# A change to a kernel

A Trainium2 kernel in raw Bass for eight cores. Each change is traced through the code before it is run; then its result is given, and at the end why.

## The reference

~~~python
import numpy as np
import jax
import jax.numpy as jnp
def _softmax(x, axis=-1):
    return jax.nn.softmax(x, axis=axis)
def _gelu(x):
    return jax.nn.gelu(x, approximate=True)
def _silu(x):
    return jax.nn.silu(x)
def _sigmoid(x):
    return jax.nn.sigmoid(x)
def _layernorm(x, axis=-1, eps=1e-5):
    m = jnp.mean(x, axis=axis, keepdims=True)
    v = jnp.var(x, axis=axis, keepdims=True)
    return (x - m) / jnp.sqrt(v + eps)
def _scatter_add(tgt, idx, src, axis=0):
    return tgt.at[idx].add(src)
def _segment_sum(src, seg, n):
    return jax.ops.segment_sum(src, seg, n)
kernel_name = 'mk_adj_resnorm_d1_adj_128_955b45'
def setup_inputs(seed: int = 0):
    np.random.seed(seed)
    _w = jnp.asarray
    def _rec_inputs():
        import jax
        import jax.numpy as jnp
        _gk = jax.random.key(seed)
        x = -0.000929 + 1 * jax.random.normal(jax.random.fold_in(_gk, 1), (8192, 128), jnp.float32)
        _w = (1.0 + jnp.arange(8192, dtype=jnp.float32)) ** -0.5
        _w = _w / _w.mean()
        _pij = jnp.clip(0.000976562 * _w[:, None] * _w[None, :], 0.0, 1.0)
        _a = jax.random.uniform(jax.random.fold_in(_gk, 2), (8192, 8192)) < _pij
        adj = _a.astype(jnp.int32)
        return x, adj
    x, adj = _rec_inputs()
    def _L0_gnn_setup():
        import jax, jax.numpy as jnp
        import numpy as np
        NEG_INF = -1000000000.0
        key = jax.random.key(seed)
        k1, k2, k3, k4 = jax.random.split(key, 4)
        N, Fin, Fout = (8192, 128, 128)
        h = jax.random.normal(k1, (N, Fin), dtype=jnp.float32)
        adj = jax.random.randint(k2, (N, N), 0, 2, dtype=jnp.int32)
        W = jax.random.normal(k3, (Fin, Fout), dtype=jnp.float32) * (1.0 / np.sqrt(Fin))
        a = jax.random.normal(k4, (2 * Fout,), dtype=jnp.float32) * (1.0 / np.sqrt(2 * Fout))
        return {'h': h, 'adj': adj, 'W': W, 'a': a}
    _L0_gnn_all = _L0_gnn_setup()
    _L0_gnn_in = {k: v for k, v in _L0_gnn_all.items() if k in ('W', 'a', )}
    del _L0_gnn_all
    return {
        "x": x,
        "adj": adj,
        "L0_gnn_W": _L0_gnn_in["W"],
        "L0_gnn_a": _L0_gnn_in["a"],
    }
def reference(x, adj, L0_gnn_W, L0_gnn_a):
    import jax
    import jax.numpy as jnp
    def _L0_gnn_ref(h, adj, W, a):
        import jax, jax.numpy as jnp
        import numpy as np
        NEG_INF = -1000000000.0
        Fout = W.shape[1]
        Wh = h @ W
        a1, a2 = (a[:Fout], a[Fout:])
        s_key = Wh @ a1
        s_qry = Wh @ a2
        e = jax.nn.leaky_relu(s_qry[:, None] + s_key[None, :], negative_slope=0.2)
        scores = jnp.where(adj > 0, e, jnp.float32(NEG_INF))
        attention = jax.nn.softmax(scores, axis=1)
        h_prime = attention @ Wh
        return jax.nn.elu(h_prime)
    x = _layernorm(x + _L0_gnn_ref(x, adj, L0_gnn_W, L0_gnn_a), axis=-1)
    return x
_drawn_inputs = setup_inputs
def setup_inputs(seed=0):
    import zlib
    import numpy as np
    out = dict(_drawn_inputs(seed))
    spreads = {}
    factors = {}
    for name, (base, spread) in spreads.items():
        noise = np.random.default_rng([zlib.crc32(name.encode()), seed]).standard_normal(out[name].shape)
        drawn = base * np.exp(spread * noise) if base else spread * noise
        out[name] = jnp.asarray(drawn.astype(out[name].dtype))
    for name, factor in factors.items():
        out[name] = (out[name] * factor).astype(out[name].dtype)
    return out
~~~

## The kernel

This version passes the check below.

~~~python
from contextlib import ExitStack
import concourse.bass as bass
from concourse import mybir
CORES = 8
P = 128
N = 8192
D = 128
E = D + 1
NQ = N // CORES
HQ = NQ // 2
T = NQ // P
NB = N // P
CHUNKS = [T, 8, 12, 12, 12, 12]
START = [sum(CHUNKS[:c]) for c in range(len(CHUNKS))]
END = [START[c] + CHUNKS[c] for c in range(len(CHUNKS))]
NC = len(CHUNKS)
BIG = max(CHUNKS[1:])
X_PIECES = [(0, 0, 4, -1), (0, 4, 8, -1), (1, 0, 4, 6), (1, 4, 8, 7)]
X_PIECES += [(2, 4 * k, 4 * k + 4, 9 + 2 * k) for k in range(3)]
X_PIECES += [(c, 4 * k, 4 * k + 4, START[c] - 10 + 2 * k) for c in range(3, NC) for k in range(3)]
X_FIRST = {START[c] + lo: k for k, (c, lo, hi, before) in enumerate(X_PIECES)}
X_COUNT = [sum(piece[0] <= c for piece in X_PIECES) for c in range(NC)]
DOT_SLOTS = 8
EXP_LAG = 1
MERGE_LAG = 6
ADJ_SLOTS = 12
MASK_SLOTS = 8
W_SLOTS = 14
HALVED = [0, 1, NB - 1]
TAIL = 8
UNITS = [(0, 3), (3, 5), (5, 7), (7, 8)]
NU = len(UNITS)
STORE_ORDER = [0, 1, 2, 3]
TRANSPOSE_LAG = 4
PROJECT_LAG = {3: 8, 2: 8, 1: 7}
WARM = (5, 3, 7)
SLOPE = 0.8
OPEN = 2.0 ** 96
FLOOR = -82.0
LIMIT = 2.0 ** 95
EPS = 1e-5
TINY = 2.0 ** -100
SCORE_AFTER = {5: [2, 3]}
SCORE_AFTER.update({X_PIECES[k][3]: [k] for k in range(X_COUNT[1], len(X_PIECES))})
ARGS_AFTER = {6: 1}
ARGS_AFTER.update({X_PIECES[X_COUNT[c] - 1][3] + 1: c for c in range(2, NC)})
MERGE_AFTER = {END[c] + MERGE_LAG - 1: c for c in range(1, NC - 1)}
def build(nc, x, xT, adjT, W, WTa, out):
    F32, BF16, I32 = mybir.dt.float32, mybir.dt.bfloat16, mybir.dt.int32
    ALU, ACT, AX = mybir.AluOpType, mybir.ActivationFunctionType, mybir.AxisListType
    ctx = ExitStack()
    with ctx:
        def sb(name, shape, dt=F32):
            return ctx.enter_context(nc.sbuf_tensor(name, shape, dt))
        def sem(name):
            return ctx.enter_context(nc.semaphore(name))
        ident = sb("ident", [P, P])
        ones = sb("ones", [P, P])
        over_n = sb("over_n", [P, P])
        minus_half = sb("minus_half", [P, 3])
        wa_t = sb("wa_t", [P, D + 2])
        w_in = sb("w_in", [P, D])
        k_key = sb("k_key", [P, D])
        k_qry = sb("k_qry", [P, P])
        s_t = sb("s_t", [P, T, P])
        xq_t = s_t[:, :, :].rearrange("p t q -> p (t q)")
        xs = [sb("x_own", [P, T, D])] + [sb(f"x_ring{i}", [P, BIG, D]) for i in range(2)]
        zs = [sb("z_own", [P, T, E])] + [sb(f"z_ring{i}", [P, BIG, E]) for i in range(2)]
        xk = [xs[0 if c == 0 else 1 + c % 2] for c in range(NC)]
        z = [zs[0 if c == 0 else 1 + c % 2] for c in range(NC)]
        dot = sb("dot", [P, DOT_SLOTS, D])
        sk = sb("sk", [P, NB])
        sk_max = sb("sk_max", [P, NC])
        kmax = sb("kmax", [P, NC])
        g_bias = sb("g_bias", [P, 1])
        b_arg = sb("b_arg", [P, NB])
        u_arg = sb("u_arg", [P, NB])
        f_arg = sb("f_arg", [P, NC])
        u = sb("u", [P, NB])
        f = sb("f", [P, NC])
        r = sb("r", [P, NQ])
        adj = sb("adj", [P, ADJ_SLOTS, NQ], I32)
        mask = sb("mask", [P, MASK_SLOTS, NQ], BF16)
        wts = sb("wts", [P, W_SLOTS, NQ])
        x_acc = sb("x_acc", [P, 4, D])
        x_sum = sb("x_sum", [P, D])
        x_mean = sb("x_mean", [P, E])
        x_less1 = sb("x_less1", [P, T, D])
        merged = sb("merged", [P, T, E])
        s = sb("s", [P, T, E])
        rden = sb("rden", [P, T])
        h_scaled = sb("h_scaled", [P, T, D])
        e = sb("exp_h", [P, T, D])
        o = e
        y = sb("y", [P, T, D])
        stats = sb("stats", [P, T, 6])
        mean_var = sb("mean_var", [P, T, 2])
        var_eps = sb("var_eps", [P, T])
        rstd = sb("rstd", [P, T])
        shift = sb("shift", [P, T])
        acc_a = ctx.enter_context(nc.psum_tensor("acc_a", [P, 4, 512], F32))
        acc_b = ctx.enter_context(nc.psum_tensor("acc_b", [P, 3, 512], F32))
        spare = ctx.enter_context(nc.psum_tensor("spare", [P, 512], F32))
        in_a = [(NC - 1 - c) % 2 == 0 for c in range(NC)]
        warm_ps = (acc_a if in_a[0] else acc_b)[:, 0, 0:P]
        k_qry_ps = (acc_a if in_a[0] else acc_b)[:, 2, 0:P]
        sq_ps = [(acc_a if in_a[1] else acc_b)[:, half, :] for half in range(2)]
        k_key_ps = spare[:, 0:D]
        x_mean_ps = spare[:, 0:D]
        st_ps = [acc_b[:, i, 0:3 * P].rearrange("p (t d) -> p t d", d=P) for i in range(2)]
        h_ps = [bank[:, 0:3 * D].rearrange("p (t d) -> p t d", d=D) for bank in (acc_b[:, 2, :], spare)]
        def place(c, t):
            if in_a[c]:
                return next((n, t - lo) for n, (lo, hi) in enumerate(UNITS) if lo <= t < hi)
            return t // 3, t % 3
        def acc(c, t):
            bank, k = place(c, t)
            return (acc_a if in_a[c] else acc_b)[:, bank, k * E:(k + 1) * E]
        def chunk_of(i):
            return next(c for c in range(NC) if i < END[c])
        def parts_of(c):
            flat = merged[:, :, :].rearrange("p t e -> p (t e)")
            six = flat[:, 0:6 * E].rearrange("p (k n) -> p k n", k=2)
            four = flat[:, 3 * E:7 * E].rearrange("p (k n) -> p k n", k=2)
            if in_a[c]:
                return [(flat[:, 0:3 * E], acc_a[:, 0, 0:3 * E]), (four, acc_a[:, 1:3, 0:2 * E]),
                        (flat[:, 7 * E:8 * E], acc_a[:, 3, 0:E])]
            return [(six, acc_b[:, 0:2, 0:3 * E]), (flat[:, 6 * E:8 * E], acc_b[:, 2, 0:2 * E])]
        s_wa = sem("wT_and_a_loaded")
        s_w = sem("w_loaded")
        s_xq = [sem(f"xT_half{half}_loaded") for half in range(2)]
        s_x = [sem(f"x_piece{k}_loaded") for k in range(len(X_PIECES))]
        s_adj = [sem(f"adj_loaded{i}") for i in range(ADJ_SLOTS)]
        s_ones = sem("ones_ready")
        s_const = sem("constants_ready")
        s_kk = sem("k_key_in_psum")
        s_kq = sem("k_qry_in_psum")
        s_kqc = sem("k_qry_copied")
        s_sq = sem("query_scores_in_psum")
        s_dots = sem("chunks_scored")
        s_sk = sem("key_blocks_scored")
        s_kmax = sem("kmax_ready")
        s_g = sem("g_bias_ready")
        s_arg = sem("exponents_ready")
        s_bu = sem("b_u_f_ready")
        s_re = sem("r_exponentials_ready")
        s_r = sem("r_ready")
        s_z = sem("pieces_of_z_ready")
        s_xa = sem("chunks_of_x_summed")
        s_mask_half = sem("first_halves_of_masks_ready")
        s_mask = sem("masks_ready")
        s_wts_half = sem("first_halves_of_weight_blocks_ready")
        s_wts = sem("weight_blocks_ready")
        s_used = sem("weight_blocks_used")
        s_merge = sem("chunks_merged")
        s_xs = sem("x_sum_ready")
        s_xl = sem("x_less1_ready")
        s_xm = sem("x_mean_in_psum")
        s_xt = sem("x_mean_ready")
        s_base = sem("earlier_sums_ready")
        s_acc = sem("units_summed")
        s_s = sem("units_of_sums_ready")
        s_stp = sem("transposed_sums_in_psum")
        s_st = sem("transposed_sums_copied")
        s_h = sem("h_in_psum")
        s_pos = sem("positive_parts_ready")
        s_rd = sem("rden_ready")
        s_hc = sem("h_scaled")
        s_exp = sem("exp_ready")
        s_y = sem("y_ready")
        s_stats = sem("statistics_ready")
        s_var = sem("variances_ready")
        s_rstd = sem("rstd_ready")
        s_shift = sem("shifts_of_large_units_ready")
        s_o = [sem(f"out_of_unit{n}_ready") for n in range(NU)]
        s_out = sem("out_stored")
        s_dve = sem("vector_steps")
        s_pool = sem("gpsimd_steps")
        block = ctx.enter_context(nc.Block())
        @block.sync
        def _(sp):
            sp.dma_start(wa_t[:, :], WTa).then_inc(s_wa, 16)
            def load_x(k):
                c, lo, hi, _ = X_PIECES[k]
                if c >= 3:
                    sp.wait_ge(s_dots, c - 1)
                    sp.wait_ge(s_z, X_COUNT[c - 2])
                    sp.wait_ge(s_xa, c - 1)
                rows = x[START[c] * P:END[c] * P, :].rearrange("(p b) d -> p b d", p=P)
                sp.dma_start(xk[c][:, lo:hi, :], rows[:, lo:hi, :]).then_inc(s_x[k], 16)
            load_x(0)
            load_x(1)
            for half in range(2):
                q = slice(half * HQ, half * HQ + HQ)
                sp.dma_start(xq_t[:, q], xT[:, q]).then_inc(s_xq[half], 16)
            for i in range(NB):
                for k, (_, _, _, before) in enumerate(X_PIECES):
                    if before == i:
                        load_x(k)
                if i == NB // 2:
                    sp.dma_start(w_in[:, :], W).then_inc(s_w, 16)
                if i == ADJ_SLOTS:
                    sp.wait_ge(s_wts, 1)
                if i >= ADJ_SLOTS:
                    sp.wait_ge(s_mask, i - ADJ_SLOTS + 1)
                sp.dma_start(adj[:, i % ADJ_SLOTS, :], adjT[i, :, :]).then_inc(s_adj[i % ADJ_SLOTS], 16)
            rows = out.rearrange("(p t) d -> p t d", t=T)
            for n, (lo, hi) in sorted(enumerate(UNITS), key=lambda unit: STORE_ORDER.index(unit[0])):
                sp.wait_ge(s_o[n], 1)
                sp.dma_start(rows[:, lo:hi, :], o[:, lo:hi, :]).then_inc(s_out, 16)
            sp.wait_ge(s_out, 16 * NU)
        @block.gpsimd
        def _(pool):
            steps = [0]
            def after(ins):
                steps[0] += 1
                ins.then_inc(s_pool, 1)
                pool.wait_ge(s_pool, steps[0])
            after(nc.gpsimd.memset(ident[:, :], 0.0))
            nc.gpsimd.affine_select(out=ident[:, :], in_=ident[:, :], compare_op=ALU.not_equal, fill=1.0, base=0,
                                    pattern=[[-1, P]], channel_multiplier=1).then_inc(s_const, 1)
            nc.gpsimd.memset(over_n[:, :], 1.0 / N)
            nc.gpsimd.memset(x_acc[:, :, :], 0.0)
            nc.gpsimd.memset(x_mean[:, D:E], TINY)
            nc.gpsimd.memset(minus_half[:, :], -0.5).then_inc(s_const, 1)
            pool.wait_ge(s_const, 2)
            def sum_x(c):
                for lo in range(0, CHUNKS[c], 4):
                    add = nc.gpsimd.tensor_tensor(x_acc[:, :, :], x_acc[:, :, :], xk[c][:, lo:lo + 4, :], ALU.add)
                    if lo + 4 < CHUNKS[c]:
                        after(add)
                add.then_inc(s_xa, 1)
                pool.wait_ge(s_xa, c + 1)
            for c in range(NC):
                pool.wait_ge(s_dots, c + 1)
                nc.gpsimd.partition_all_reduce(kmax[:, c:c + 1], sk_max[:, c:c + 1], P,
                                               bass.bass_isa.ReduceOp.max).then_inc(s_kmax, 1)
                pool.wait_ge(s_bu, c + 1)
                for k in range(X_COUNT[c - 1] if c else 0, X_COUNT[c]):
                    _, lo, hi, _ = X_PIECES[k]
                    pool.wait_ge(s_x[k], 16)
                    nc.gpsimd.tensor_tensor(z[c][:, lo:hi, 0:D], xk[c][:, lo:hi, :],
                                            z[c][:, lo:hi, D:E].to_broadcast([P, hi - lo, D]), ALU.mult).then_inc(s_z, 1)
                sum_x(c)
            after(nc.gpsimd.tensor_tensor(x_acc[:, 0:2, :], x_acc[:, 0:2, :], x_acc[:, 2:4, :], ALU.add))
            nc.gpsimd.tensor_tensor(x_sum[:, :], x_acc[:, 0, :], x_acc[:, 1, :], ALU.add).then_inc(s_xs, 1)
            nc.gpsimd.tensor_scalar(x_less1[:, :, :], xk[0][:, :, :], -1.0, None, ALU.add).then_inc(s_xl, 1)
            for n, (lo, hi) in enumerate(UNITS):
                pool.wait_ge(s_var, n + 1)
                nc.gpsimd.tensor_tensor(rstd[:, lo:hi], var_eps[:, lo:hi], minus_half[:, 0:hi - lo], ALU.pow)\
                    .then_inc(s_rstd, 1)
        @block.scalar
        def _(act):
            act.wait_ge(s_ones, 1)
            nc.scalar.activation(f[:, 0:1], ones[:, 0:1], ACT.Exp)
            act.wait_ge(s_kq, 1)
            nc.scalar.activation(k_qry[:, :], k_qry_ps, ACT.Copy).then_inc(s_kqc, 1)
            def masks(i, lo=0, hi=NQ):
                act.wait_ge(s_adj[i % ADJ_SLOTS], 16 * (i // ADJ_SLOTS) + 16)
                if i >= MASK_SLOTS:
                    act.wait_ge(s_wts, i - MASK_SLOTS + 1)
                return nc.scalar.activation(mask[:, i % MASK_SLOTS, lo:hi], adj[:, i % ADJ_SLOTS, lo:hi],
                                            ACT.Relu, scale=OPEN)
            def exponentials(c):
                n, cols = CHUNKS[c], slice(START[c], END[c])
                act.wait_ge(s_arg, c + 1)
                if c >= 3:
                    act.wait_ge(s_used, END[c - 2])
                nc.scalar.activation(u[:, cols], u_arg[:, cols], ACT.Exp, scale=-SLOPE)
                if c >= 1:
                    nc.scalar.activation(f[:, c:c + 1], f_arg[:, c:c + 1], ACT.Exp)
                nc.scalar.activation(z[c][:, 0:n, D], b_arg[:, cols], ACT.Exp).then_inc(s_bu, 1)
            for half in range(2):
                q = slice(half * HQ, half * HQ + HQ)
                act.wait_ge(s_sq, half + 1)
                act.wait_ge(s_g, 1)
                nc.scalar.activation(r[:, q], sq_ps[half], ACT.Exp, scale=SLOPE, bias=g_bias[:, :]).then_inc(s_re, 1)
                if half == 0:
                    exponentials(0)
                else:
                    masks(0, HQ, NQ).then_inc(s_mask, 1)
            for i in range(1, NB):
                if i in HALVED:
                    masks(i, 0, HQ).then_inc(s_mask_half, 1)
                    masks(i, HQ, NQ).then_inc(s_mask, 1)
                else:
                    masks(i).then_inc(s_mask, 1)
                if i - EXP_LAG in ARGS_AFTER:
                    exponentials(ARGS_AFTER[i - EXP_LAG])
                if i == END[0] + MERGE_LAG - 1:
                    act.wait_ge(s_used, END[0])
                    for m, sums in parts_of(0):
                        last = nc.scalar.activation(m, sums, ACT.Copy)
                    last.then_inc(s_merge, 1)
            def copy_transposed(n):
                lo, hi = UNITS[n]
                act.wait_ge(s_stp, n + 1)
                nc.scalar.activation(s_t[:, lo:hi, :], st_ps[n % 2][:, 0:hi - lo, :], ACT.Copy).then_inc(s_st, 1)
            def exp_h(n):
                lo, hi = UNITS[n]
                act.wait_ge(s_hc, n + 1)
                nc.scalar.activation(e[:, lo:hi, :], h_scaled[:, lo:hi, :], ACT.Exp).then_inc(s_exp, 1)
            def normalise_unit(n):
                lo, hi = UNITS[n]
                act.wait_ge(s_shift, n + 1)
                for t in range(lo, hi):
                    last = nc.scalar.activation(o[:, t, :], y[:, t, :], ACT.Identity, scale=rstd[:, t:t + 1],
                                                bias=shift[:, t:t + 1])
                last.then_inc(s_o[n], 1)
            copy_transposed(0)
            exp_h(0)
            copy_transposed(1)
            exp_h(1)
            normalise_unit(0)
            copy_transposed(2)
            copy_transposed(3)
            exp_h(2)
            exp_h(3)
            normalise_unit(1)
        @block.vector
        def _(dve):
            steps = [0]
            def after(ins):
                steps[0] += 1
                ins.then_inc(s_dve, 1)
                dve.wait_ge(s_dve, steps[0])
            nc.vector.memset(ones[:, :], 1.0).then_inc(s_ones, 1)
            dve.wait_ge(s_kk, 1)
            after(nc.vector.tensor_copy(k_key[:, :], k_key_ps))
            def score(k):
                c, lo, hi, _ = X_PIECES[k]
                dve.wait_ge(s_x[k], 16)
                for j in range(START[c] + lo, START[c] + hi):
                    if j >= DOT_SLOTS:
                        dve.wait_ge(s_sk, j - DOT_SLOTS + 1)
                    nc.vector.scalar_tensor_tensor(
                        out=dot[:, j % DOT_SLOTS, :], in0=xk[c][:, j - START[c], :], scalar=1.0, in1=k_key[:, :],
                        op0=ALU.mult, op1=ALU.mult, accum_out=sk[:, j:j + 1]).then_inc(s_sk, 1)
                if hi == CHUNKS[c]:
                    dve.wait_ge(s_sk, END[c])
                    nc.vector.reduce_max(sk_max[:, c:c + 1], sk[:, 0:END[c]], AX.X).then_inc(s_dots, 1)
            def exponents(c):
                cols = slice(START[c], END[c])
                dve.wait_ge(s_kmax, c + 1)
                if c == 0:
                    nc.vector.tensor_scalar(g_bias[:, :], kmax[:, 0:1], SLOPE, None, ALU.mult).then_inc(s_g, 1)
                else:
                    nc.vector.tensor_tensor(f_arg[:, c:c + 1], kmax[:, c - 1:c], kmax[:, c:c + 1], ALU.subtract)
                nc.vector.tensor_scalar(u_arg[:, cols], sk[:, cols], kmax[:, 0:1], FLOOR, ALU.subtract, ALU.max)
                nc.vector.tensor_scalar(b_arg[:, cols], sk[:, cols], kmax[:, c:c + 1], None, ALU.subtract)\
                    .then_inc(s_arg, 1)
            def weights(i, lo=0, hi=NQ):
                if i >= W_SLOTS and lo == 0:
                    dve.wait_ge(s_used, i - W_SLOTS + 1)
                return nc.vector.scalar_tensor_tensor(
                    out=wts[:, i % W_SLOTS, lo:hi], in0=r[:, lo:hi], scalar=u[:, i:i + 1],
                    in1=mask[:, i % MASK_SLOTS, lo:hi], op0=ALU.max, op1=ALU.min)
            def half_weights(i, half):
                if half == 1:
                    dve.wait_ge(s_mask, i + 1)
                elif i > 0:
                    dve.wait_ge(s_mask_half, HALVED.index(i))
                weights(i, half * HQ, half * HQ + HQ).then_inc((s_wts_half, s_wts)[half], 1)
            def merge(c):
                dve.wait_ge(s_used, END[c])
                dve.wait_ge(s_merge, c)
                for m, sums in parts_of(c):
                    last = nc.vector.scalar_tensor_tensor(out=m, in0=m, scalar=f[:, c:c + 1], in1=sums,
                                                          op0=ALU.mult, op1=ALU.add)
                last.then_inc(s_merge, 1)
            score(0)
            score(1)
            exponents(0)
            dve.wait_ge(s_adj[0], 16)
            after(nc.vector.tensor_scalar(mask[:, 0, 0:HQ], adj[:, 0, 0:HQ], OPEN, 0.0, ALU.mult, ALU.max))
            for half in range(2):
                q = slice(half * HQ, half * HQ + HQ)
                dve.wait_ge(s_re, half + 1)
                nc.vector.tensor_scalar(r[:, q], r[:, q], LIMIT, None, ALU.min).then_inc(s_r, 1)
                dve.wait_ge(s_r, half + 1)
                dve.wait_ge(s_bu, 1)
                half_weights(0, half)
            chunk = 0
            for i in range(NB):
                if chunk_of(i) != chunk:
                    chunk = chunk_of(i)
                    dve.wait_ge(s_bu, chunk + 1)
                if i in HALVED:
                    if i >= 1:
                        half_weights(i, 0)
                        half_weights(i, 1)
                else:
                    dve.wait_ge(s_mask, i + 1)
                    weights(i).then_inc(s_wts, 1)
                for k in SCORE_AFTER.get(i, []):
                    score(k)
                if i in ARGS_AFTER:
                    exponents(ARGS_AFTER[i])
                if i in MERGE_AFTER:
                    merge(MERGE_AFTER[i])
            dve.wait_ge(s_xm, 1)
            nc.vector.tensor_scalar(x_mean[:, 0:D], x_mean_ps, TINY, None, ALU.mult).then_inc(s_xt, 1)
            dve.wait_ge(s_xt, 1)
            dve.wait_ge(s_merge, NC - 1)
            nc.vector.scalar_tensor_tensor(out=merged[:, :, :], in0=merged[:, :, :], scalar=f[:, NC - 1:NC],
                                           in1=x_mean[:, :].unsqueeze(1).to_broadcast([P, T, E]),
                                           op0=ALU.mult, op1=ALU.add).then_inc(s_base, 1)
            dve.wait_ge(s_base, 1)
            def sums(n):
                lo, hi = UNITS[n]
                dve.wait_ge(s_acc, n + 1)
                nc.vector.tensor_tensor(s[:, lo:hi, :], merged[:, lo:hi, :],
                                        acc_a[:, n, 0:(hi - lo) * E].rearrange("p (t e) -> p t e", e=E), ALU.add)\
                    .then_inc(s_s, 1)
                dve.wait_ge(s_s, n + 1)
                nc.vector.reciprocal(rden[:, lo:hi], s[:, lo:hi, D]).then_inc(s_rd, 1)
            def scale_h(n):
                lo, hi = UNITS[n]
                dve.wait_ge(s_h, n + 1)
                dve.wait_ge(s_rd, n + 1)
                h = h_ps[n % 2][:, 0:hi - lo, :]
                if hi - lo == 1:
                    last = nc.vector.tensor_scalar(h_scaled[:, lo, :], h[:, 0, :], rden[:, lo:hi], None, ALU.mult)
                else:
                    last = nc.vector.tensor_tensor(h_scaled[:, lo:hi, :], h,
                                                   rden[:, lo:hi].unsqueeze(2).to_broadcast([P, hi - lo, D]), ALU.mult)
                last.then_inc(s_hc, 1)
            def positive(n):
                lo, hi = UNITS[n]
                dve.wait_ge(s_hc, n + 1)
                dve.wait_ge(s_xl, 1)
                nc.vector.scalar_tensor_tensor(out=y[:, lo:hi, :], in0=h_scaled[:, lo:hi, :], scalar=0.0,
                                               in1=x_less1[:, lo:hi, :], op0=ALU.max, op1=ALU.add).then_inc(s_pos, 1)
            def residual(n):
                lo, hi = UNITS[n]
                dve.wait_ge(s_pos, n + 1)
                dve.wait_ge(s_exp, n + 1)
                nc.vector.scalar_tensor_tensor(out=y[:, lo:hi, :], in0=e[:, lo:hi, :], scalar=1.0,
                                               in1=y[:, lo:hi, :], op0=ALU.min, op1=ALU.add).then_inc(s_y, 1)
            def statistics(n):
                lo, hi = UNITS[n]
                dve.wait_ge(s_y, n + 1)
                for t in range(lo, hi):
                    last = nc.vector.bn_stats(stats[:, t, :], y[:, t, :])
                last.then_inc(s_stats, 1)
            def variance(n):
                lo, hi = UNITS[n]
                dve.wait_ge(s_stats, n + 1)
                for t in range(lo, hi):
                    last = nc.vector.bn_aggr(mean_var[:, t, :], stats[:, t, :])
                after(last)
                nc.vector.tensor_scalar(var_eps[:, lo:hi], mean_var[:, lo:hi, 1], EPS, None, ALU.add).then_inc(s_var, 1)
            def shift_unit(n):
                lo, hi = UNITS[n]
                dve.wait_ge(s_rstd, n + 1)
                nc.vector.scalar_tensor_tensor(out=shift[:, lo:hi], in0=mean_var[:, lo:hi, 0], scalar=-1.0,
                                               in1=rstd[:, lo:hi], op0=ALU.mult, op1=ALU.mult).then_inc(s_shift, 1)
            def normalise(n):
                lo, hi = UNITS[n]
                dve.wait_ge(s_rstd, n + 1)
                for t in range(lo, hi):
                    last = nc.vector.tensor_scalar(o[:, t, :], y[:, t, :], mean_var[:, t, 0:1], rstd[:, t:t + 1],
                                                   ALU.subtract, ALU.mult)
                last.then_inc(s_o[n], 1)
            sums(0)
            scale_h(0)
            positive(0)
            residual(0)
            sums(1)
            statistics(0)
            variance(0)
            scale_h(1)
            positive(1)
            shift_unit(0)
            residual(1)
            statistics(1)
            sums(2)
            variance(1)
            sums(3)
            scale_h(2)
            positive(2)
            shift_unit(1)
            scale_h(3)
            residual(2)
            positive(3)
            residual(3)
            statistics(2)
            statistics(3)
            variance(2)
            variance(3)
            normalise(2)
            normalise(3)
        @block.tensor
        def _(pe):
            def keep_warm(n):
                for _ in range(n):
                    nc.tensor.matmul(warm_ps, ones[:, :], ones[:, :], start=True, stop=True)
            pe.wait_ge(s_ones, 1)
            keep_warm(WARM[0])
            w_t = wa_t[:, 0:D]
            pe.wait_ge(s_wa, 16)
            nc.tensor.matmul(k_key_ps, wa_t[:, D:D + 1].to_broadcast([P, P]), w_t, start=True, stop=True)\
                .then_inc(s_kk, 1)
            nc.tensor.matmul(k_qry_ps, w_t, wa_t[:, D + 1:D + 2].to_broadcast([P, P]), start=True, stop=True)\
                .then_inc(s_kq, 1)
            keep_warm(WARM[1])
            pe.wait_ge(s_kqc, 1)
            for half in range(2):
                pe.wait_ge(s_xq[half], 16)
                nc.tensor.matmul(sq_ps[half], k_qry[:, :], xq_t[:, half * HQ:half * HQ + HQ],
                                 start=True, stop=True).then_inc(s_sq, 1)
            keep_warm(WARM[2])
            def product(c, i, t):
                return nc.tensor.matmul(acc(c, t), wts[:, i % W_SLOTS, t * P:(t + 1) * P], z[c][:, i - START[c], :],
                                        start=i == START[c] and place(c, t)[1] == 0, stop=i == END[c] - 1,
                                        skip_group_check=True)
            def wait_for_weights(i, t):
                if i in HALVED and t == 0:
                    pe.wait_ge(s_wts_half, HALVED.index(i) + 1)
                elif t == (T // 2 if i in HALVED else 0):
                    pe.wait_ge(s_wts, i + 1)
            def wait_for_z(i):
                if i in X_FIRST:
                    pe.wait_ge(s_z, X_FIRST[i] + 1)
            for i in range(NB - TAIL):
                c = chunk_of(i)
                wait_for_z(i)
                if i == START[c]:
                    if c >= 2:
                        pe.wait_ge(s_merge, c - 1)
                    if c == 1:
                        pe.wait_ge(s_re, 2)
                for t in range(T):
                    wait_for_weights(i, t)
                    last = product(c, i, t)
                last.then_inc(s_used, 1)
            pe.wait_ge(s_xs, 1)
            nc.tensor.matmul(x_mean_ps, over_n[:, :], x_sum[:, :], start=True, stop=True).then_inc(s_xm, 1)
            def transposes(n):
                lo, hi = UNITS[n]
                pe.wait_ge(s_s, n + 1)
                if n == 0:
                    pe.wait_ge(s_merge, NC - 1)
                if n >= 2:
                    pe.wait_ge(s_st, n - 1)
                for t in range(lo, hi):
                    last = nc.tensor.transpose(st_ps[n % 2][:, t - lo, :], s[:, t, 0:D], ident[:, :])
                last.then_inc(s_stp, 1)
            def project(n):
                lo, hi = UNITS[n]
                pe.wait_ge(s_st, n + 1)
                pe.wait_ge(s_w, 16)
                if n >= 2:
                    pe.wait_ge(s_hc, n - 1)
                for t in range(lo, hi):
                    last = nc.tensor.matmul(h_ps[n % 2][:, t - lo, :], s_t[:, t, :], w_in[:, :],
                                            start=True, stop=True)
                last.then_inc(s_h, 1)
            at = {}
            for n, (lo, hi) in enumerate(UNITS):
                at.setdefault(min(hi * TAIL + TRANSPOSE_LAG, T * TAIL) - 1, []).append((transposes, n))
                at.setdefault(min(hi * TAIL + PROJECT_LAG[hi - lo], T * TAIL) - 1, []).append((project, n))
            for k in range(T * TAIL):
                t, i = k // TAIL, NB - TAIL + k % TAIL
                if t == 0:
                    wait_for_z(i)
                wait_for_weights(i, t)
                last = product(NC - 1, i, t)
                if i == NB - 1 and t + 1 in [hi for _, hi in UNITS]:
                    last.then_inc(s_acc, 1)
                for step, n in at.get(k, []):
                    step(n)
def kernel(x, adj, L0_gnn_W, L0_gnn_a):
    import numpy as np
    import concourse.bacc as bacc
    from concourse.bass_utils import run_bass_kernel_spmd
    x, adj, W, a = (np.asarray(v) for v in (x, adj, L0_gnn_W, L0_gnn_a))
    def key_order(core):
        return (np.arange(N) + core * NQ) % N
    def blocks(adj_own, order):
        by_query = adj_own.reshape(P, T, N).transpose(1, 0, 2).reshape(NQ, N)
        by_key = by_query.T[order]
        parts = [by_key[START[c] * P:END[c] * P].reshape(P, CHUNKS[c], NQ).transpose(1, 0, 2) for c in range(NC)]
        return np.ascontiguousarray(np.concatenate(parts))
    maps = []
    for core in range(CORES):
        own = slice(core * NQ, (core + 1) * NQ)
        order = key_order(core)
        maps.append({
            "x": np.ascontiguousarray(x[order]),
            "xT": np.ascontiguousarray(x[own].reshape(P, T, D).transpose(2, 1, 0).reshape(D, NQ)),
            "adjT": blocks(adj[own], order),
            "W": np.ascontiguousarray(W),
            "WTa": np.ascontiguousarray(np.concatenate([W.T, a.reshape(2, D).T], axis=1)),
        })
    nc = bacc.Bacc("TRN2", target_bir_lowering=False, num_devices=1)
    args = [nc.dram_tensor(k, v.shape, mybir.dt.from_np(v.dtype), kind="ExternalInput").ap()
            for k, v in maps[0].items()]
    out = nc.dram_tensor("out", (NQ, D), mybir.dt.float32, kind="ExternalOutput").ap()
    build(nc, *args, out)
    results = run_bass_kernel_spmd(nc, maps, core_ids=list(range(CORES))).results
    return np.concatenate([results[core]["out"] for core in range(CORES)])
~~~

## The check

Each version is built for the chip and then run in the instruction-level simulator with its race detector on. The run must end, and the outputs must be finite and agree with the reference within bounds. A version can fail by a data race, a semaphore race, a deadlock, NaN or inf, wrong values, a read of memory that it has not written, or a refusal by the build. The simulator fills memory that was never written with NaN and refuses most reads of bytes that still belong to an earlier tile. The race detector takes semaphore waits and drains, with what follows from them, as order. Queue order serves between TensorE's matmuls and transposes, except in the row-tile case below; on another engine it does not order a compute instruction's write after an earlier compute instruction's read, whatever the distance. It also counts as data races, when nothing orders them, two engines on one PSUM bank and 32-partition quadrant, reads included; two matmuls from different row tiles of one tiling mode into one bank and quadrant; and two Pool instructions in which different Q7 cores both read or both write the same 16 partitions, the cores being counted from each operand's start partition. A wait on an engine's compute instruction covers its earlier compute instructions. Most reads of SBUF or PSUM bytes last written under another tensor's name are refused, padding included.

## Change 1, to the kernel above

~~~diff
--- before.py
+++ after.py
@@ -10,18 +10,16 @@
 HQ = NQ // 2
 T = NQ // P
 NB = N // P
-CHUNKS = [T, 8, 12, 12, 12, 12]
+CHUNKS = [T, 8, 12, 16, 20]
 START = [sum(CHUNKS[:c]) for c in range(len(CHUNKS))]
 END = [START[c] + CHUNKS[c] for c in range(len(CHUNKS))]
 NC = len(CHUNKS)
-BIG = max(CHUNKS[1:])
-X_PIECES = [(0, 0, 4, -1), (0, 4, 8, -1), (1, 0, 4, 6), (1, 4, 8, 7)]
-X_PIECES += [(2, 4 * k, 4 * k + 4, 9 + 2 * k) for k in range(3)]
-X_PIECES += [(c, 4 * k, 4 * k + 4, START[c] - 10 + 2 * k) for c in range(3, NC) for k in range(3)]
-X_FIRST = {START[c] + lo: k for k, (c, lo, hi, before) in enumerate(X_PIECES)}
+X_PIECES = [(0, 0, 4, -1), (0, 4, 8, -1), (1, 0, 4, 1), (1, 4, 8, 2)]
+X_PIECES += [(2, 4 * k, 4 * k + 4, 5 + k) for k in range(3)]
+X_PIECES += [(3, 4 * k, 4 * k + 4, 11 + 2 * k) for k in range(4)]
+X_PIECES += [(4, 4 * k, 4 * k + 4, 24 + 2 * k) for k in range(5)]
 X_COUNT = [sum(piece[0] <= c for piece in X_PIECES) for c in range(NC)]
 DOT_SLOTS = 8
-EXP_LAG = 1
 MERGE_LAG = 6
 ADJ_SLOTS = 12
 MASK_SLOTS = 8
@@ -40,11 +38,16 @@
 LIMIT = 2.0 ** 95
 EPS = 1e-5
 TINY = 2.0 ** -100
-SCORE_AFTER = {5: [2, 3]}
-SCORE_AFTER.update({X_PIECES[k][3]: [k] for k in range(X_COUNT[1], len(X_PIECES))})
-ARGS_AFTER = {6: 1}
-ARGS_AFTER.update({X_PIECES[X_COUNT[c] - 1][3] + 1: c for c in range(2, NC)})
+SCORE_AFTER = {1: [2], 2: [3], 7: [4], 8: [5], 9: [6], 13: [7], 15: [8], 17: [9], 19: [10],
+               26: [11], 28: [12], 30: [13], 32: [14], 34: [15]}
+ARGS_AFTER = {5: 1, 13: 2, 25: 3, 41: 4}
+SUM_AFTER = {43: 0, 45: 1, 47: 2, 51: 3, 54: 4}
+X_SUM_AFTER = 55
+X_MEAN_BEFORE = 55
 MERGE_AFTER = {END[c] + MERGE_LAG - 1: c for c in range(1, NC - 1)}
+SPREAD_AFTER = {3: 1, 10: 2, 20: 3, 35: 4}
+EXP_AFTER = {START[c] - 1: c for c in range(1, NC)}
+X_LESS1_AFTER = 58
 def build(nc, x, xT, adjT, W, WTa, out):
     F32, BF16, I32 = mybir.dt.float32, mybir.dt.bfloat16, mybir.dt.int32
     ALU, ACT, AX = mybir.AluOpType, mybir.ActivationFunctionType, mybir.AxisListType
@@ -64,10 +67,8 @@
         k_qry = sb("k_qry", [P, P])
         s_t = sb("s_t", [P, T, P])
         xq_t = s_t[:, :, :].rearrange("p t q -> p (t q)")
-        xs = [sb("x_own", [P, T, D])] + [sb(f"x_ring{i}", [P, BIG, D]) for i in range(2)]
-        zs = [sb("z_own", [P, T, E])] + [sb(f"z_ring{i}", [P, BIG, E]) for i in range(2)]
-        xk = [xs[0 if c == 0 else 1 + c % 2] for c in range(NC)]
-        z = [zs[0 if c == 0 else 1 + c % 2] for c in range(NC)]
+        x_all = sb("x_all", [P, NB, D])
+        z_all = sb("z_all", [P, NB, E])
         dot = sb("dot", [P, DOT_SLOTS, D])
         sk = sb("sk", [P, NB])
         sk_max = sb("sk_max", [P, NC])
@@ -82,17 +83,17 @@
         adj = sb("adj", [P, ADJ_SLOTS, NQ], I32)
         mask = sb("mask", [P, MASK_SLOTS, NQ], BF16)
         wts = sb("wts", [P, W_SLOTS, NQ])
-        x_acc = sb("x_acc", [P, 4, D])
+        x_part = sb("x_part", [P, NC, D])
         x_sum = sb("x_sum", [P, D])
         x_mean = sb("x_mean", [P, E])
-        x_less1 = sb("x_less1", [P, T, D])
-        merged = sb("merged", [P, T, E])
-        s = sb("s", [P, T, E])
+        merged = z_all[:, 0:T, :]
+        s = z_all[:, T:2 * T, :]
+        x_less1 = x_all[:, 0:T, :]
+        y = x_all[:, T:2 * T, :]
+        e = x_all[:, 2 * T:3 * T, :]
+        h_scaled = x_all[:, 3 * T:4 * T, :]
         rden = sb("rden", [P, T])
-        h_scaled = sb("h_scaled", [P, T, D])
-        e = sb("exp_h", [P, T, D])
         o = e
-        y = sb("y", [P, T, D])
         stats = sb("stats", [P, T, 6])
         mean_var = sb("mean_var", [P, T, 2])
         var_eps = sb("var_eps", [P, T])
@@ -107,6 +108,7 @@
         sq_ps = [(acc_a if in_a[1] else acc_b)[:, half, :] for half in range(2)]
         k_key_ps = spare[:, 0:D]
         x_mean_ps = spare[:, 0:D]
+        spread_ps = spare[:, P:2 * P]
         st_ps = [acc_b[:, i, 0:3 * P].rearrange("p (t d) -> p t d", d=P) for i in range(2)]
         h_ps = [bank[:, 0:3 * D].rearrange("p (t d) -> p t d", d=D) for bank in (acc_b[:, 2, :], spare)]
         def place(c, t):
@@ -119,7 +121,7 @@
         def chunk_of(i):
             return next(c for c in range(NC) if i < END[c])
         def parts_of(c):
-            flat = merged[:, :, :].rearrange("p t e -> p (t e)")
+            flat = merged.rearrange("p t e -> p (t e)")
             six = flat[:, 0:6 * E].rearrange("p (k n) -> p k n", k=2)
             four = flat[:, 3 * E:7 * E].rearrange("p (k n) -> p k n", k=2)
             if in_a[c]:
@@ -138,14 +140,14 @@
         s_kqc = sem("k_qry_copied")
         s_sq = sem("query_scores_in_psum")
         s_dots = sem("chunks_scored")
+        s_spread = sem("greatest_scores_in_psum")
         s_sk = sem("key_blocks_scored")
-        s_kmax = sem("kmax_ready")
         s_g = sem("g_bias_ready")
         s_arg = sem("exponents_ready")
         s_bu = sem("b_u_f_ready")
         s_re = sem("r_exponentials_ready")
         s_r = sem("r_ready")
-        s_z = sem("pieces_of_z_ready")
+        s_z = sem("blocks_of_z_ready")
         s_xa = sem("chunks_of_x_summed")
         s_mask_half = sem("first_halves_of_masks_ready")
         s_mask = sem("masks_ready")
@@ -182,12 +184,8 @@
             sp.dma_start(wa_t[:, :], WTa).then_inc(s_wa, 16)
             def load_x(k):
                 c, lo, hi, _ = X_PIECES[k]
-                if c >= 3:
-                    sp.wait_ge(s_dots, c - 1)
-                    sp.wait_ge(s_z, X_COUNT[c - 2])
-                    sp.wait_ge(s_xa, c - 1)
                 rows = x[START[c] * P:END[c] * P, :].rearrange("(p b) d -> p b d", p=P)
-                sp.dma_start(xk[c][:, lo:hi, :], rows[:, lo:hi, :]).then_inc(s_x[k], 16)
+                sp.dma_start(x_all[:, START[c] + lo:START[c] + hi, :], rows[:, lo:hi, :]).then_inc(s_x[k], 16)
             load_x(0)
             load_x(1)
             for half in range(2):
@@ -220,31 +218,8 @@
             nc.gpsimd.affine_select(out=ident[:, :], in_=ident[:, :], compare_op=ALU.not_equal, fill=1.0, base=0,
                                     pattern=[[-1, P]], channel_multiplier=1).then_inc(s_const, 1)
             nc.gpsimd.memset(over_n[:, :], 1.0 / N)
-            nc.gpsimd.memset(x_acc[:, :, :], 0.0)
             nc.gpsimd.memset(x_mean[:, D:E], TINY)
             nc.gpsimd.memset(minus_half[:, :], -0.5).then_inc(s_const, 1)
-            pool.wait_ge(s_const, 2)
-            def sum_x(c):
-                for lo in range(0, CHUNKS[c], 4):
-                    add = nc.gpsimd.tensor_tensor(x_acc[:, :, :], x_acc[:, :, :], xk[c][:, lo:lo + 4, :], ALU.add)
-                    if lo + 4 < CHUNKS[c]:
-                        after(add)
-                add.then_inc(s_xa, 1)
-                pool.wait_ge(s_xa, c + 1)
-            for c in range(NC):
-                pool.wait_ge(s_dots, c + 1)
-                nc.gpsimd.partition_all_reduce(kmax[:, c:c + 1], sk_max[:, c:c + 1], P,
-                                               bass.bass_isa.ReduceOp.max).then_inc(s_kmax, 1)
-                pool.wait_ge(s_bu, c + 1)
-                for k in range(X_COUNT[c - 1] if c else 0, X_COUNT[c]):
-                    _, lo, hi, _ = X_PIECES[k]
-                    pool.wait_ge(s_x[k], 16)
-                    nc.gpsimd.tensor_tensor(z[c][:, lo:hi, 0:D], xk[c][:, lo:hi, :],
-                                            z[c][:, lo:hi, D:E].to_broadcast([P, hi - lo, D]), ALU.mult).then_inc(s_z, 1)
-                sum_x(c)
-            after(nc.gpsimd.tensor_tensor(x_acc[:, 0:2, :], x_acc[:, 0:2, :], x_acc[:, 2:4, :], ALU.add))
-            nc.gpsimd.tensor_tensor(x_sum[:, :], x_acc[:, 0, :], x_acc[:, 1, :], ALU.add).then_inc(s_xs, 1)
-            nc.gpsimd.tensor_scalar(x_less1[:, :, :], xk[0][:, :, :], -1.0, None, ALU.add).then_inc(s_xl, 1)
             for n, (lo, hi) in enumerate(UNITS):
                 pool.wait_ge(s_var, n + 1)
                 nc.gpsimd.tensor_tensor(rstd[:, lo:hi], var_eps[:, lo:hi], minus_half[:, 0:hi - lo], ALU.pow)\
@@ -264,12 +239,18 @@
             def exponentials(c):
                 n, cols = CHUNKS[c], slice(START[c], END[c])
                 act.wait_ge(s_arg, c + 1)
-                if c >= 3:
-                    act.wait_ge(s_used, END[c - 2])
                 nc.scalar.activation(u[:, cols], u_arg[:, cols], ACT.Exp, scale=-SLOPE)
                 if c >= 1:
                     nc.scalar.activation(f[:, c:c + 1], f_arg[:, c:c + 1], ACT.Exp)
-                nc.scalar.activation(z[c][:, 0:n, D], b_arg[:, cols], ACT.Exp).then_inc(s_bu, 1)
+                nc.scalar.activation(z_all[:, cols, D], b_arg[:, cols], ACT.Exp).then_inc(s_bu, 1)
+            def scaled_x(i):
+                c = chunk_of(i)
+                act.wait_ge(s_bu, c + 1)
+                for k, (of, lo, hi, _) in enumerate(X_PIECES):
+                    if i == START[of] + lo:
+                        act.wait_ge(s_x[k], 16)
+                nc.scalar.activation(z_all[:, i, 0:D], x_all[:, i, :], ACT.Copy, scale=z_all[:, i, D:E])\
+                    .then_inc(s_z, 1)
             for half in range(2):
                 q = slice(half * HQ, half * HQ + HQ)
                 act.wait_ge(s_sq, half + 1)
@@ -277,6 +258,7 @@
                 nc.scalar.activation(r[:, q], sq_ps[half], ACT.Exp, scale=SLOPE, bias=g_bias[:, :]).then_inc(s_re, 1)
                 if half == 0:
                     exponentials(0)
+                    scaled_x(0)
                 else:
                     masks(0, HQ, NQ).then_inc(s_mask, 1)
             for i in range(1, NB):
@@ -285,13 +267,18 @@
                     masks(i, HQ, NQ).then_inc(s_mask, 1)
                 else:
                     masks(i).then_inc(s_mask, 1)
-                if i - EXP_LAG in ARGS_AFTER:
-                    exponentials(ARGS_AFTER[i - EXP_LAG])
+                scaled_x(i)
+                if i in EXP_AFTER:
+                    exponentials(EXP_AFTER[i])
                 if i == END[0] + MERGE_LAG - 1:
                     act.wait_ge(s_used, END[0])
                     for m, sums in parts_of(0):
                         last = nc.scalar.activation(m, sums, ACT.Copy)
                     last.then_inc(s_merge, 1)
+                if i == X_LESS1_AFTER:
+                    act.wait_ge(s_xa, 1)
+                    act.wait_ge(s_z, T)
+                    nc.scalar.activation(x_less1, x_less1, ACT.Copy, bias=-1.0).then_inc(s_xl, 1)
             def copy_transposed(n):
                 lo, hi = UNITS[n]
                 act.wait_ge(s_stp, n + 1)
@@ -334,14 +321,15 @@
                     if j >= DOT_SLOTS:
                         dve.wait_ge(s_sk, j - DOT_SLOTS + 1)
                     nc.vector.scalar_tensor_tensor(
-                        out=dot[:, j % DOT_SLOTS, :], in0=xk[c][:, j - START[c], :], scalar=1.0, in1=k_key[:, :],
+                        out=dot[:, j % DOT_SLOTS, :], in0=x_all[:, j, :], scalar=1.0, in1=k_key[:, :],
                         op0=ALU.mult, op1=ALU.mult, accum_out=sk[:, j:j + 1]).then_inc(s_sk, 1)
                 if hi == CHUNKS[c]:
                     dve.wait_ge(s_sk, END[c])
                     nc.vector.reduce_max(sk_max[:, c:c + 1], sk[:, 0:END[c]], AX.X).then_inc(s_dots, 1)
             def exponents(c):
                 cols = slice(START[c], END[c])
-                dve.wait_ge(s_kmax, c + 1)
+                dve.wait_ge(s_spread, c + 1)
+                after(nc.vector.reduce_max(kmax[:, c:c + 1], spread_ps, AX.X))
                 if c == 0:
                     nc.vector.tensor_scalar(g_bias[:, :], kmax[:, 0:1], SLOPE, None, ALU.mult).then_inc(s_g, 1)
                 else:
@@ -368,6 +356,9 @@
                     last = nc.vector.scalar_tensor_tensor(out=m, in0=m, scalar=f[:, c:c + 1], in1=sums,
                                                           op0=ALU.mult, op1=ALU.add)
                 last.then_inc(s_merge, 1)
+            def sum_x(c):
+                nc.vector.tensor_reduce(x_part[:, c, :], x_all[:, START[c]:END[c], :].rearrange("p b d -> p d b"),
+                                        AX.X, ALU.add).then_inc(s_xa, 1)
             score(0)
             score(1)
             exponents(0)
@@ -398,11 +389,17 @@
                     exponents(ARGS_AFTER[i])
                 if i in MERGE_AFTER:
                     merge(MERGE_AFTER[i])
+                if i in SUM_AFTER:
+                    sum_x(SUM_AFTER[i])
+                if i == X_SUM_AFTER:
+                    dve.wait_ge(s_xa, NC)
+                    nc.vector.tensor_reduce(x_sum[:, :], x_part[:, :, :].rearrange("p c d -> p d c"),
+                                            AX.X, ALU.add).then_inc(s_xs, 1)
             dve.wait_ge(s_xm, 1)
             nc.vector.tensor_scalar(x_mean[:, 0:D], x_mean_ps, TINY, None, ALU.mult).then_inc(s_xt, 1)
             dve.wait_ge(s_xt, 1)
             dve.wait_ge(s_merge, NC - 1)
-            nc.vector.scalar_tensor_tensor(out=merged[:, :, :], in0=merged[:, :, :], scalar=f[:, NC - 1:NC],
+            nc.vector.scalar_tensor_tensor(out=merged, in0=merged, scalar=f[:, NC - 1:NC],
                                            in1=x_mean[:, :].unsqueeze(1).to_broadcast([P, T, E]),
                                            op0=ALU.mult, op1=ALU.add).then_inc(s_base, 1)
             dve.wait_ge(s_base, 1)
@@ -509,9 +506,8 @@
                 pe.wait_ge(s_xq[half], 16)
                 nc.tensor.matmul(sq_ps[half], k_qry[:, :], xq_t[:, half * HQ:half * HQ + HQ],
                                  start=True, stop=True).then_inc(s_sq, 1)
-            keep_warm(WARM[2])
             def product(c, i, t):
-                return nc.tensor.matmul(acc(c, t), wts[:, i % W_SLOTS, t * P:(t + 1) * P], z[c][:, i - START[c], :],
+                return nc.tensor.matmul(acc(c, t), wts[:, i % W_SLOTS, t * P:(t + 1) * P], z_all[:, i, :],
                                         start=i == START[c] and place(c, t)[1] == 0, stop=i == END[c] - 1,
                                         skip_group_check=True)
             def wait_for_weights(i, t):
@@ -519,23 +515,31 @@
                     pe.wait_ge(s_wts_half, HALVED.index(i) + 1)
                 elif t == (T // 2 if i in HALVED else 0):
                     pe.wait_ge(s_wts, i + 1)
-            def wait_for_z(i):
-                if i in X_FIRST:
-                    pe.wait_ge(s_z, X_FIRST[i] + 1)
+            def spread(c):
+                pe.wait_ge(s_dots, c + 1)
+                if c == 0:
+                    pe.wait_ge(s_const, 1)
+                nc.tensor.matmul(spread_ps, sk_max[:, c:c + 1].to_broadcast([P, P]), ident[:, :],
+                                 start=True, stop=True).then_inc(s_spread, 1)
+            spread(0)
+            keep_warm(WARM[2])
             for i in range(NB - TAIL):
                 c = chunk_of(i)
-                wait_for_z(i)
+                pe.wait_ge(s_z, i + 1)
                 if i == START[c]:
                     if c >= 2:
                         pe.wait_ge(s_merge, c - 1)
                     if c == 1:
                         pe.wait_ge(s_re, 2)
+                if i == X_MEAN_BEFORE:
+                    pe.wait_ge(s_xs, 1)
+                    nc.tensor.matmul(x_mean_ps, over_n[:, :], x_sum[:, :], start=True, stop=True).then_inc(s_xm, 1)
                 for t in range(T):
                     wait_for_weights(i, t)
                     last = product(c, i, t)
                 last.then_inc(s_used, 1)
-            pe.wait_ge(s_xs, 1)
-            nc.tensor.matmul(x_mean_ps, over_n[:, :], x_sum[:, :], start=True, stop=True).then_inc(s_xm, 1)
+                if i in SPREAD_AFTER:
+                    spread(SPREAD_AFTER[i])
             def transposes(n):
                 lo, hi = UNITS[n]
                 pe.wait_ge(s_s, n + 1)
@@ -563,7 +567,7 @@
             for k in range(T * TAIL):
                 t, i = k // TAIL, NB - TAIL + k % TAIL
                 if t == 0:
-                    wait_for_z(i)
+                    pe.wait_ge(s_z, i + 1)
                 wait_for_weights(i, t)
                 last = product(NC - 1, i, t)
                 if i == NB - 1 and t + 1 in [hi for _, hi in UNITS]:
~~~

### Trace

1. The hunks, in the order of the diff.
- Constants: `CHUNKS` becomes [8, 8, 12, 16, 20], so `NC` is 5. START = 0, 8, 16, 28, 44; END = 8, 16, 28, 44, 64. `X_PIECES` has 16 entries. `BIG`, `X_FIRST` and `EXP_LAG` go.
- Schedules: new tables for scores, arguments, sums, spreads and exponentials.
- SBUF: rings become `x_all` and `z_all`; `merged`, `s`, `x_less1`, `y`, `e` and `h_scaled` become views; `x_part` replaces `x_acc`.
- PSUM: `spread_ps` is `spare[:, 128:256]`.
- Semaphores: `s_spread` comes, `s_kmax` goes.
- SP: the ring waits go.
- Pool: the x_acc memset, `pool.wait_ge(s_const, 2)`, all-reduce, z products, sums, `s_xs` and `s_xl` go.
- ACT: `scaled_x(i)` per block, and an in-place `x_less1`.
- DVE: kmax reduced from PSUM, `sum_x`, and x_sum with `s_xs`.
- PE: `spread(c)`, per-block `s_z` waits, and the x_mean matmul moved before block 55.

2. Does SBUF fit? Per partition:
- ident, ones, over_n, w_in, k_key, k_qry: 3072; wa_t 520; minus_half 12; s_t 4096.
- x_all 32768; z_all 33024; dot 4096; r 4096.
- sk, b_arg, u_arg, u: 1024; sk_max, kmax, f_arg, f: 80; g_bias 4.
- adj 49152; mask 16384; wts 57344.
- x_part 2560; x_sum 512; x_mean 516; rden, stats, mean_var, var_eps, rstd, shift: 384.

The sum is 209644 bytes. The Trainium skill's SBUF page gives about 208 KiB usable, 212992 bytes. About 3.3 KB is left, and rounding each small tensor up to 32 bytes takes only a few hundred bytes at most. It fits.

3. Do the parities still place the banks? `in_a` is now true for c = 0, 2, 4. Warm matmuls use acc_a bank 0, k_qry_ps acc_a bank 2, sq_ps acc_b banks 0 and 1. Chunk 1 writes acc_b only after `pe.wait_ge(s_re, 2)`. Chunk 0 starts after `s_kqc`. The last chunk is in acc_a, as `sums(n)` requires. This closes.

4. Can spread collide in `spare`? DVE copies k_key_ps with `after(...)` before scoring, and `spread(0)` waits `s_dots` 1. Later spreads wait for dots 2, 3, 4, 5, which DVE signals after trips 2, 9, 19 and 34. The previous reads of spread_ps are before the loop and at trips 5, 13 and 25, each followed by its `after`. So each write follows the earlier read. The operand `sk_max[:, c:c + 1].to_broadcast([P, P])` against ident yields sk_max[n] in column n on every partition; reduce_max then gives the global maximum. `ident` is covered by `pe.wait_ge(s_const, 1)`, the increment of affine_select.

5. Can the new loop lock? At the start PE waits `s_dots` 1, DVE needs only x pieces and k_key, DVE then needs spread 1, and ACT needs `s_g`; no cycle. Chunk 1: dots 2 at DVE trip 2, spread after PE 3, exponents at DVE 5, ACT exponentials after its block 7, DVE waits `s_bu` 2 at trip 8. Middle: chunk 3 is scored by DVE 19, spread after PE 20, arguments at DVE 25, exponentials after ACT 27. Last: dots 5 at DVE 34, spread after PE 35, arguments at 41, exponentials after 43. Merges run at ACT 13 and DVE 21, 33, 49; PE needs counts 1, 2, 3 at blocks 16, 28, 44. For x_mean, DVE finishes `s_xs` after trip 55, needing only 42 used blocks, and PE waits for it at block 55. No cycle.

6. Are the views reused safely? `merged` is blocks 0..7 of z_all; ACT writes it after `act.wait_ge(s_used, END[0])`, and PE had waited `s_z` 8. `s` is blocks 8..15; DVE writes after `s_acc`. `y` follows `s_xl`, which covers ACT's scaled_x reads, and `dve.wait_ge(s_xa, NC)` covers DVE's own reads. `h_scaled` follows `s_h`, which rests on ACT's copy_transposed. `e` follows `s_hc`. The in-place x_less1 waits `s_xa` 1 and `s_z` T. Names agree, since each view belongs to the tensor whose blocks it reuses, `x_all` or `z_all`. This closes.

7. Is `scaled_x` fed? Its scale `z_all[:, i, D:E]` is written in exponentials(c), and `act.wait_ge(s_bu, c + 1)` precedes it. Each piece's first block waits `s_x[k]`. The Trainium skill's ScalarE page allows a per-partition pointer scale. An immediate bias of -1.0 is among that instruction's operands too.

8. Which waits went with the removed Pool block? Pool now runs:
`nc.gpsimd.affine_select(...)...then_inc(s_const, 1)`
`nc.gpsimd.memset(over_n[:, :], 1.0 / N)`
`nc.gpsimd.memset(x_mean[:, D:E], TINY)`
`nc.gpsimd.memset(minus_half[:, :], -0.5).then_inc(s_const, 1)`
and then `pool.wait_ge(s_var, n + 1)`. Who orders the over_n memset before PE's `nc.tensor.matmul(x_mean_ps, over_n[:, :], x_sum[:, :], ...)`? Before the change, `s_xs` came from Pool, after `pool.wait_ge(s_const, 2)`, so it covered the memset. Now `s_xs` comes from a DVE tensor_reduce.

9. Is there another path? PE's only wait on Pool is `s_const` 1, in spread(0). That count is met by affine_select, which stands before the over_n memset, so it covers nothing later. DVE's waits up to X_SUM_AFTER are on `s_kk`, `s_x`, `s_sk`, `s_spread`, `s_adj`, `s_re`, `s_r`, `s_bu`, `s_mask`, `s_mask_half`, `s_used`, `s_merge`, `s_xa` and its own steps; none comes from Pool. ACT waits on none either, and SP on none. `s_kmax` and Pool's `s_z`, which used to carry this order, are gone. No wait anywhere asks for `s_const` 2. The read of over_n on PE is therefore unordered with its write, however much time passes between them.

10. Do the neighbours suffer alike? DVE reads `x_mean[:, :]`, with column D from Pool, in the merged update; its waits `s_xm`, `s_xt` and `s_merge` come from PE, DVE, and ACT with DVE. The TINY memset is also unordered. Pool's own first pow reads minus_half after only `s_var`, whose chain reaches Pool no later than affine_select. The Trainium skill's architecture page says engines synchronise only through semaphores, and unsynced access to one memory is a hazard.

11. Could this show as a value or a semaphore fault instead? In time the memsets end long before block 55, so the bytes would be right. `s_const` has increments from one engine only, in order, and spread's wait for 1 belongs to the first. What remains is a data race.

12. Weighing: the unordered over_n read by the x_mean matmul is certain on every schedule and is met first; the x_mean column and minus_half follow. Space, banks, schedule and views close. The forecast is that the race detector reports a data race on over_n.

Verdict before the run: it fails with a data race (chance of passing: 4 in 100).

### Result

The version failed with a data race.

~~~text
RaceCondition: Single-core race (core 0)
READ(over_n) without proper synchronization with prior op WRITE(over_n) which is Pool instruction #8, but this READ is only synchronized with Pool instructions through #7.
Prior Instruction I-205 :  PL Memset out=[dt.float32@over_n_set:[[128, 128], [1, 128]]] mode=Const constant=956301312 
Current Instruction I-1704 :  PE Matmult wait:S[x_sum_ready]>=1 out=[dt.float32@spare_set:[[512, 128], [1, 128]]] in=[dt.float32@x_sum_set:[[128, 128], [1, 128]], dt.float32@over_n_set:[[128, 128], [1, 128]]] start_tensor_calc=True stop_tensor_calc=True tile_size=(128, 128) tile_position=(0, 0)  update:S[x_mean_in_psum]++1
~~~

## Trying a fix

Steps 8 and 9 found this fault. I-205 is Pool's instruction #8, the `over_n` memset; PE's order reaches only #7, the affine_select behind `s_const` 1. I-1704 waits solely for DVE's `s_xs`. Count 2 in `spread(0)` covers all three memsets, including step 10's two readers.

~~~diff
--- before.py
+++ after.py
@@ -519,5 +519,5 @@
                 pe.wait_ge(s_dots, c + 1)
                 if c == 0:
-                    pe.wait_ge(s_const, 1)
+                    pe.wait_ge(s_const, 2)
                 nc.tensor.matmul(spread_ps, sk_max[:, c:c + 1].to_broadcast([P, P]), ident[:, :],
                                  start=True, stop=True).then_inc(s_spread, 1)
~~~

Count 2 comes from the `minus_half` memset, so it covers `over_n` and column D of `x_mean` too. `s_spread` carries the order to DVE, and `s_var` carries it back to Pool's pow. Pool issues these increments without waiting for another engine, so no cycle forms, and no space is added. The remaining risk is a later race among the reused views or a wrong value behind the first fault; the recounted waits show neither. Chance of passing: 90 in 100.

The patched version passed the check.

The run confirms that one count cures the `over_n` race, and that no second fault shows in views, banks or values; the patched version was not run on a chip. `s_spread`, and later `s_xm` and `s_var`, carry the order on to DVE and Pool. Given up is the overlap of `spread(0)` with the three memsets, since `ident` needs only count 1. A wait just before the `x_mean_ps` matmul is another place.

## Why change 1 failed

The rule, from the check's text and the message, is that a wait covers only the instructions up to the one it waits on. In the passing kernel the memset and the matmul stood protected: Pool waited for `s_const` 2 before it raised `s_xs`, and PE waits on `s_xs`.

The Trainium skill's architecture page calls unsynced access a real hazard, but whether a chip would read old bytes so late is not run and is unclear.

The trace in hindsight. The forecast was right; steps 8 and 9 decided it. Step 5 is false in "needing only 42 used blocks": `merge(3)` at trip 49 waits for `s_used` END[3] = 44. PE can use its first 44 blocks without waiting for `s_xs`, which it first asks for at block 55, so there is still no cycle. Step 11's "end long before block 55" is a timing guess, not run. The patched version keeps the change's space, banks, views and schedule, with x_mean before block 55, and passes, so those closings hold with its one stronger wait. Step 10's second faults, the TINY column and minus_half, were not reported in the failing version, whose run stopped at the first race; the patched one has neither, since both follow from the count 2 in `spread(0)`.

To carry over. When work moves off an engine and a semaphore changes its producer, list the setup writes that the old producer's wait covered, and check that each remaining reader is still ordered after that write, directly or through other waits: by an increment on the write itself or, where a compute instruction made it, by an increment on a later compute instruction of the same engine or by a drain.
